# A change to a kernel

A Trainium2 kernel in raw Bass. Each change is traced through the code before it is run; then its result is given, and at the end why.

## The inputs

The reference program's inputs, by name, type and shape:

~~~text
L0_attn_x: float32 [4, 1024, 1024]
L0_attn_Wq: float32 [1024, 1024]
L0_attn_Wk: float32 [256, 1024]
L0_attn_Wv: float32 [256, 1024]
L0_attn_Wo: float32 [1024, 1024]
L0_ffn_in_gamma: float32 [1024]
L0_ffn_in_beta: float32 [1024]
L0_ffn_agg_w: float32 [1024, 1024]
L0_ffn_agg_b: float32 [1024]
L0_ffn_pn_gamma: float32 [1024]
L0_ffn_pn_beta: float32 [1024]
L0_ffn_d1_w: float32 [1024, 4096]
L0_ffn_d1_b: float32 [4096]
L0_ffn_d2_w: float32 [4096, 1024]
L0_ffn_d2_b: float32 [1024]
L0_ffn_bc_w: float32 [1024, 1024]
L0_ffn_bc_b: float32 [1024]
L0_ffn_gate_w: float32 [1024, 1024]
L0_ffn_gate_b: float32 [1024]
L0_ffn_out_gamma: float32 [1024]
L0_ffn_out_beta: float32 [1024]
~~~

## The kernel

This version passes the check below. Parts that the changes do not touch are left out, as marked.

~~~python
from contextlib import ExitStack
import concourse.bass as bass
from concourse import mybir
F32 = mybir.dt.float32
F32R = mybir.dt.float32r
ACT = mybir.ActivationFunctionType
ALU = mybir.AluOpType
AX = mybir.AxisListType
P = 128
B, T, C = 4, 1024, 1024
HEADS, KV, HS = 16, 4, 64
WINDOW, SINK = 512, 4
HID = 4096
KB = C // P
TB = T // P
HB = HID // P
BANK = 512
WB = WINDOW // P
PADDED = P + 4
# ... lines 20 to 27 left out
GROUP = HEADS // KV
UNITS = KV * TB
PT_SLOTS = 6
COLS = 32
# ... lines 32 to 34 left out
def after(n):
    return n + 1
# ... lines 37 to 45 left out
def ln_statistics(dve, ln, n, src, rows, st, mv):
    for half in range(2):
        last = dve.bn_stats(st[0:rows, half, :], src[:, half * BANK:(half + 1) * BANK])
# ... lines 49 to 51 left out
    dve.bn_aggr(mv[0:rows, :], st[0:rows, :, :]).then_inc(ln.var_done, 1)
def ln_rstd(pool, ln, n, mv, rstd, rows, eps, minus_half):
    pool.wait_ge(ln.var_done, n + 1)
    pool.tensor_tensor(rstd[0:rows, 1:2], mv[0:rows, 1:2], eps[0:rows, :], ALU.add).then_inc(ln.eps_added, 1)
# ... lines 56 to 77 left out
def taken_before(u):
    b, s = divmod(u, UNITS)
    whole = sum(taken_of(qb) for qb in range(TB))
    return (KV * b + s // TB) * whole + sum(taken_of(qb) for qb in range(s % TB))
def blocks_before(u):
    b, s = divmod(u, UNITS)
    whole = sum(blocks_of(qb) for qb in range(TB))
    return (KV * b + s // TB) * whole + sum(blocks_of(qb) for qb in range(s % TB))
# ... lines 86 to 93 left out
def unit_with_block(m):
    whole = sum(blocks_of(qb) for qb in range(TB))
    u, left = TB * (m // whole), m % whole
    while left >= blocks_of(u % TB):
# ... lines 98 to 103 stand in the diff
        return ctx.enter_context(nc.sbuf_tensor(name, shape, dt))
    def ps(name, cols):
        return ctx.enter_context(nc.psum_tensor(name, [P, cols], F32))
    def sem(name):
        return sems.enter_context(nc.semaphore(name))
    WIDTH = WIDE + SINK
    SINKS = 3 * GROUP * SINK
    x_hi, x_lo, w, ident, y = shared
    k_hi = sb("k_hi", [P, K_TILES, TB, PADDED], F32R)
    k_lo = sb("k_lo", [P, K_TILES, TB, PADDED], F32R)
    v = sb("v", [P, 3, TB, 2, HS])
    q = sb("q", [P, GROUP, T], F32R)
    q_hi, q_lo = q[:, 0:GROUP // 2, :], q[:, GROUP // 2:GROUP, :]
    probs = sb("probs", [P, 2 * GROUP, WIDTH])
    xn = [sb(f"xn{t}", [P, C])[:, :] for t in range(2)]
# ... lines 119 to 127 left out
    fw = [sb(f"fw{s}", [P, 4 * BANK]) for s in range(2)]
    rows = sb("rows", [P, BANK])
    small_rows = sb("small_rows", [P, C + 2 * P])
    thought = small_rows[0:B, 0:C]
    t_rows = small_rows[COLS:COLS + B, 0:C]
    bias_rows = small_rows[64:64 + B, 0:C]
    sink_rows = slice(64, 64 + SINKS)
    low_rows = slice(96, 96 + GROUP * SINK)
    v_raw = small_rows[:, C:C + 2 * P].rearrange("p (m n) -> p m n", m=2)
# ... lines 137 to 140 left out
    affine = sb("affine", [P, 4, KB])
    d1_bias = sb("d1_bias", [P, HB])
    h_pre = sb("h_pre", [P, HB, B])
    cols = sb("cols", [P, HB * B + COLS - B])
    cols_view = cols[:, 0:HB * B].rearrange("p (k b) -> p k b", b=B)
    probs_flat, pt_flat = probs[:, :, :].rearrange("p s n -> p (s n)"), pt[:, :, :, :].rearrange("p s h q -> p (s h q)")
    first_raw = [probs_flat[:, C * i:C * i + C] for i in range(5)]
    first_x = xn + [pt_flat[:, C * i:C * i + C] for i in range(3)]
    vec_rows = y[0][0:4 * KB + HB, 0:P]
    s_ps = [ps(f"s_ps{n}", 2 * BANK) for n in range(2)]
    t_ps = [ps(f"t_ps{n}", BANK) for n in range(2)]
    o_ps, j_ps = ps("o_ps", BANK), ps("j_ps", BANK)
    f_ps = o_ps
    f_cols = f_ps[:, :].rearrange("p (k n) -> p k n", n=64)[:, :, COLS:COLS + B]
    small_loaded, bias_loaded, last_loaded = sem("small_loaded"), sem("bias_loaded"), sem("last_loaded")
    x_loaded = [sem(f"x_loaded{s}") for s in range(2)]
    first_x_loaded = [sem(f"first_x{s}") for s in range(5)]
    first_raw_loaded = [sem(f"first_raw{s}") for s in range(5)]
    raw_loaded = [sem(f"raw_loaded{s}") for s in range(2)]
# ... lines 160 to 165 left out
    gate_high, gate_split, ahead_loaded = sem("gate_high"), sem("gate_split"), sem("ahead_loaded")
# ... lines 167 to 175 left out
    j_full, j_hi, j_taken = sem("j_full"), sem("j_hi"), sem("j_taken")
# ... lines 177 to 179 left out
    turned, pt_ready, pv_done, y_ready = sem("turned"), sem("pt_ready"), sem("pv_done"), sem("y_ready")
# ... lines 181 to 183 left out
    t_rows_ready, cols_scaled, cols_ready = sem("t_rows_ready"), sem("cols_scaled"), sem("cols_ready")
    hid_turned, hid_ready, gelu_done = sem("hid_turned"), sem("hid_ready"), sem("gelu_done")
    folded, biased, thought_ready = sem("folded"), sem("biased"), sem("thought_ready")
# ... lines 187 to 194 left out
    def fw_source(n):
# ... lines 196 to 200 left out
        if t < D1_TILES:
            return d1_view[t // KB, t % KB]
        return pairs_of[1][t - D1_TILES]
    TILES_AT = [{s: [] for s in range(UNITS)} for _ in range(B)]
    for b in range(B - 1):
        for t in range(D1_TILES):
            TILES_AT[b][2 + t].append(t)
        for t, s in enumerate((19, 20, 21, 22, 22, 23, 23, 24, 25, 26, 26, 27, 28, 29, 30, 31)):
            TILES_AT[b][s].append(D1_TILES + t)
    for t, s in enumerate((2, 3, 4, 5, 6, 7, 8, 9, 10, 10, 11, 11, 12, 12, 13, 14, 16, 17, 18, 19, 20, 20, 21, 21,
                           22, 22, 23, 23, 24, 24, 25, 26, 29, 29, 30, 30)):
        TILES_AT[B - 1][s].append(t)
# ... lines 213 to 218 stand in the diff
    STEPS = 3 * KB
    QUERIES = {0: (2, 0, 14), 1: (2, 14, STEPS), 2: (3, 0, 14), 3: (3, 14, STEPS),
               4: (4, 0, STEPS), 5: (5, 0, 14), 6: (5, 14, STEPS),
               8: (6, 0, STEPS), 9: (7, 0, 14), 10: (7, 14, STEPS),
# ... lines 223 to 255 left out
    ORDER = [("w", t, half) for t in FIRST[0:2] for half in range(2)]
# ... lines 257 to 271 left out
    NUMBER = {made: n for n, made in enumerate(ORDER)}
# ... lines 273 to 309 left out
    def sync(sp):
        def fw_load(n):
# ... lines 312 to 316 left out
            dst = fw[n % 2][:, :].rearrange("p (two n) -> p two n", two=2) if two else fw[n % 2][:, :]
            sp.dma_start(dst, fw_source(n)).then_inc(fw_loaded[n % 2], 16)
        def v_weights(slot):
            sp.wait_ge(w_stored[slot], 16 * (KV + 1))
# ... lines 321 to 326 left out
        def store_weights(t):
            slot = weight_slot(t)
            if t in FIRST:
                sp.wait_ge(j_taken, NUMBER["w", t, 1] + 1)
# ... lines 331 to 341 left out
        def wait_made(*made):
            sp.wait_ge(j_full, NUMBER[made] + 1)
        def store_y(u):
            b, s = divmod(u, UNITS)
            g, qb = unit_of(s)
            sp.wait_ge(y_ready, u + 1)
# ... lines 348 to 352 left out
        def load_gate(k):
            if k >= 2:
                sp.wait_ge(gate_split, k - 1)
# ... lines 356 to 358 left out
        def load_ahead():
            wait_made("q", B - 1, 4 * KV - 1)
            sp.wait_ge(xs_stored, 32 * TB * B)
            for t in range(2):
                for part in range(2):
                    sp.dma_start(w[:, t, part * C:part * C + C].bitcast(F32), XS[t, part, :, :]
                                 ).then_inc(ahead_loaded, 16)
# ... lines 366 to 368 left out
        sp.dma_start(thought, x[:, T - 1, :]).then_inc(last_loaded, 16)
        sp.dma_start(bias_rows, agg_b.partition_broadcast(B)).then_inc(bias_loaded, 16)
        for n, vec in enumerate((in_gamma, in_beta, pn_gamma, pn_beta)):
            sp.dma_start(vec_rows[KB * n:KB * n + KB, :], vec.rearrange("(k p) -> k p", p=P)).then_inc(small_loaded, 16)
        sp.dma_start(vec_rows[4 * KB:4 * KB + HB, :], d1_b.rearrange("(k p) -> k p", p=P)).then_inc(small_loaded, 16)
# ... lines 374 to 393 left out
        def store_x(b, t):
            if b:
                sp.wait_ge(x_taken, x_half(b, 2 * t + 1) + 1)
            else:
                sp.wait_ge(j_taken, NUMBER["x", 0, 2 * t + 1] + 1)
# ... lines 399 to 404 left out
        for b in range(B):
            for s in range(UNITS):
# ... lines 407 to 416 left out
                if b == 0:
                    if s == 1:
                        sp.wait_ge(thought_ready, 2)
# ... lines 420 to 426 left out
                if b == B - 1:
                    if s == 26:
                        load_ahead()
                    if s == FOLD_AT:
                        sp.wait_ge(thought_ready, 2 + 2 * B)
# ... lines 432 to 450 left out
        sp.wait_ge(thought_ready, 4 + 2 * B)
        for half in range(2):
            sp.dma_start(BC[:, half, :], t_rows).then_inc(bc_stored, 16)
        store_y(UNITS * B - 2)
    def gpsimd(pool):
# ... lines 456 to 494 left out
        def k_sinks(b, m):
            pool.wait_ge(j_taken, NUMBER["k", b, 2 * m] + 1)
# ... lines 497 to 500 left out
        def v_sinks(b):
            pool.wait_ge(j_taken, NUMBER["v", b, 0] + 1)
# ... lines 503 to 520 left out
        def merge_first(u):
# ... lines 522 to 524 left out
            pool.tensor_tensor(own, own, probs[:, slots, 0:P], ALU.add).then_inc(merged, 2)
# ... lines 526 to 572 left out
    def scalar(act):
# ... lines 574 to 576 left out
        def take_high(kind, b, n):
# ... lines 578 to 580 left out
            if kind == "w":
                if b < K0:
                    act.wait_ge(w_stored[weight_slot(b)], 16)
                dst, src = w[:, weight_slot(b), bass.ts(n, BANK)], bank
            elif kind == "x":
                t, half = divmod(n, 2)
                dst, src = x_hi[:, 4 * half:4 * half + 4, bass.ts(t, P)], bank.rearrange("p (k n) -> p k n", n=P)
            elif kind == "v":
                dst = v_parts(b, n)
                src = bank[:, KV * HS:2 * KV * HS].rearrange("p (m g d) -> p m g d", m=2, g=2)
            elif kind == "k":
                m, ch = divmod(n, 2)
                dst, src = k_hi[:, m, 4 * ch:4 * ch + 4, 0:P], bank.rearrange("p (k n) -> p k n", n=P)
            else:
                dst, src = q_hi[:, n % 2, bass.ts(n // 2 % 2, BANK)], bank
            act.activation(dst, src, ACT.Copy).then_inc(j_hi, 1)
        def turned_high(u, item, half):
            act.wait_ge(x_full, 2 * turned_no(item) + half + 1)
            if item[0] == "w":
                t = item[1]
                act.wait_ge(w_stored[weight_slot(t)], 16 * stores_before(t))
                dst, src = w[:, weight_slot(t), bass.ts(half, BANK)], x_bank(u, half)
            else:
# ... lines 604 to 606 left out
                dst = x_hi[:, 4 * half:4 * half + 4, bass.ts(t, P)]
                src = x_bank(u, half).rearrange("p (k n) -> p k n", n=P)
            act.activation(dst, src, ACT.Copy).then_inc(x_high, 1)
# ... lines 610 to 630 left out
        def step(b, s):
# ... lines 632 to 654 left out
            if b == B - 1:
                for k in GATE_AT.get(s, ()):
                    act.wait_ge(j_full, NUMBER["q", B - 1, 4 * KV - 1] + 1)
                    act.wait_ge(xs_stored, 32 * TB * B)
                    act.wait_ge(raw_gate_loaded[k % 2], 16 * (k // 2) + 16)
                    act.activation(x_hi[:, k, :], xn[k % 2], ACT.Copy).then_inc(gate_high, 1)
# ... lines 661 to 700 left out
    def tensor(pe):
        pe.wait_ge(ident_ready, 1)
        pe.wait_ge(fold_ready, 1)
        def turn_rows(n, blocks=range(KB)):
            if blocks[0] == 0:
                pe.wait_ge(t_rows_ready, n + 1)
                if n > 1:
                    pe.wait_ge(y_ready, UNITS * (n - 1) if n <= B else UNITS * (B - 1) + TURN_AT - 1)
# ... lines 709 to 720 left out
        def fold_rows(n):
            pe.wait_ge(rows_ready, n + 1)
            if 0 < n < 3 * B:
                pe.wait_ge(y_ready, UNITS * (n // 3) - 1)
            if n >= 3 * B:
                pe.wait_ge(y_ready, UNITS * (B - 1) + (FOLD_AT if n == 3 * B else BC_FOLD_AT) - 1)
# ... lines 727 to 729 left out
        def wait_bank(made):
            n = NUMBER[made]
            if n >= EARLY:
                pe.wait_ge(j_taken, n)
            elif n >= len(early_banks):
                pe.wait_ge(j_taken, n - len(early_banks) + 1)
# ... lines 736 to 773 left out
        def wait_x(b, n):
            if b:
                pe.wait_ge(x_taken, x_half(b, n) + 1)
            else:
                pe.wait_ge(j_taken, NUMBER["x", 0, n] + 1)
        def v_proj(b, t):
            wait_bank(("v", b, t))
            wait_x(b, 2 * t + 1)
            if t == 0 and b == 0:
                pe.wait_ge(j_taken, NUMBER["w", V0 + 1, 1] + 1)
            if t == 0 and b:
                for slot in range(2):
                    pe.wait_ge(w_loaded[slot], 16 * (KV + 1) * (b - 1) + 16)
# ... lines 787 to 793 left out
        def proj(kind, b, n, a, z):
            slot, ch = (n % 2, n // 2 % 2) if kind == "q" else (2, n % 2)
            if a == 0:
                wait_bank((kind, b, n))
                wait_x(b, TB * ch + TB - 1)
                t = 2 * (n // 4) + slot if kind == "q" else K0 + n // 2
                if b == 0 and t in FIRST:
                    pe.wait_ge(j_taken, NUMBER["w", t, 1] + 1)
                elif b == 0:
                    pe.wait_ge(x_taken, 2 * LATER_NO[t] + 2)
                elif kind == "q":
                    pe.wait_ge(w_loaded[slot], 16 * (KV + 1) * (b - 1) + 16 * (n // 4) + 32)
# ... lines 806 to 819 left out
        def scores(b, s, pair):
# ... lines 821 to 823 left out
            if u == 0:
                pe.wait_ge(j_taken, EARLY)
            elif s % 4 == 0:
                pe.wait_ge(j_taken, NUMBER["q", b, s // 2 + pair] + 1)
            if s % TB == 0 and g % 2 == 0 and pair == 0:
                pe.wait_ge(j_taken, NUMBER["k", b, g] + 1)
            if s % TB == 4 and g % 2 == 0 and pair == 0:
                pe.wait_ge(j_taken, NUMBER["k", b, g + 1] + 1)
            if s % TB == 1 and g % 2 == 0 and pair == 0:
                pe.wait_ge(k_sink_ready, 2 * b + g // 2 + 1)
            if u or pair:
                pe.wait_ge(masked, GROUP * u + 2 * pair)
            first, width = (qb - n + 1) * PADDED, width_of(qb)
            parts = 1 if width <= BANK else 2
# ... lines 838 to 873 left out
        def values(u):
# ... lines 875 to 877 left out
            if s == 0:
                pe.wait_ge(j_taken, NUMBER["v", b, TB - 1] + 1)
            if u:
                pe.wait_ge(y_ready, u)
# ... lines 882 to 885 left out
            if b == B - 1 and s + 1 == FOLD_AT:
                pe.wait_ge(biased, B)
            if b == B - 1 and s + 1 == TURN_AT:
                pe.wait_ge(cols_ready, 2 + B)
            if b == B - 1 and s + 1 == BC_FOLD_AT:
                pe.wait_ge(thought_ready, 4 + 2 * B)
            if last_step and b + 1 < B:
                pe.wait_ge(biased, b + 1)
# ... lines 894 to 913 left out
        def turn_hidden(b, s, half):
            pe.wait_ge(rows_ready, 1 + 3 * b + half + 1)
            pe.wait_ge(y_ready, UNITS * b + s - 1)
            for i in range(4):
                last = pe.transpose(f_ps[:, bass.ts(i, P)], rows[:, bass.ts(i, P)], ident[:, :])
            last.then_inc(hid_turned, 1)
        def ffn_step(b, s):
            if TILES_AT[b][s]:
                pe.wait_ge(y_ready, UNITS * b + s - 1)
            if s in HIDDEN_AT[b]:
                pe.wait_ge(hid_ready, 2 * b + HIDDEN_AT[b][s] + 1)
            for t in TILES_AT[b][s]:
                n = AGG_TILES + STEP_TILES * b + t
                first, last = t == TILES_AT[b][s][0], t == TILES_AT[b][s][-1]
                if t < D1_TILES:
                    if t == 0:
                        pe.wait_ge(cols_ready, 2 + b)
                    k = t % KB
                    ffn_tile(n, (k, k, k, k), first, last)
                else:
                    if t == D1_TILES:
                        pe.wait_ge(gelu_done, b + 1)
                    if t == STEP_TILES:
# ... lines 937 to 945 stand in the diff
                    turn_probs(u - 1, n)
            def fill(i):
# ... lines 948 to 953 stand in the diff
            if s == 1:
                turn_rows(1 + b, range(KB // 2))
            fill(0)
            if s == 1:
                turn_rows(1 + b, range(KB // 2, KB))
            if b == B - 1 and s == FOLD_AT:
# ... lines 960 to 963 left out
                fold_rows(1 + 3 * B)
            if s in HIDDEN_AT[b]:
                turn_hidden(b, s, HIDDEN_AT[b][s])
            ffn_step(b, s)
# ... lines 968 to 973 stand in the diff
                turn_later(u, turned_in(b, s))
            if u:
                values(u - 1)
            fill(3)
# ... lines 978 to 1000 left out
            square_tile(n, n, AGG_TILES)
            if n + 1 < AGG_TILES:
                proj("q", 0, 1, STEPS // 3 * n, STEPS // 3 * n + STEPS // 3)
# ... lines 1004 to 1009 stand in the diff
    def vector(dve):
        dve.memset(small_rows[:, :], 0.0).then_inc(rows_zeroed, 1)
        dve.wait_ge(ident_ready, 1)
        for ch in range(2):
            last = dve.tensor_reduce(
                fold[:, ch, :], ident[:, :].rearrange("p (k c n) -> p c n k", k=2, c=2)[:, ch, 0:B, :], AX.X, ALU.add)
        last.then_inc(fold_ready, 1)
        dve.tensor_reduce(own_pair[:, :], ident[0:SINKS, 0:SINKS].rearrange("p (c a n) -> p a c n", c=3, a=2),
                          AX.XY, ALU.add).then_inc(own_ready, 1)
        def scale_cols(gamma, n):
            dve.wait_ge(f_turned, n + 1)
            by, shift = (affine[:, m, :].unsqueeze(2).to_broadcast([P, KB, B]) for m in (gamma, gamma + 1))
# ... lines 1022 to 1028 stand in the diff
                out = dst[:, part] if carry is None else rows[COLS * ch:COLS * ch + B, :]
                last = dve.tensor_tensor(out, f_ps[COLS * ch:COLS * ch + B, :], bias_rows[:, part], ALU.add)
                if carry is None:
# ... lines 1032 to 1042 stand in the diff
            else:
                dve.wait_ge(first_x_loaded[t % 5], 16 * (t // 5) + 16)
            if t >= 2:
                dve.wait_ge(shift_ready, TB * b + t - 1)
# ... lines 1047 to 1050 left out
        def take_low(kind, b, n):
            made = (kind, b, n)
            bank = bank_of(made)
            dve.wait_ge(j_hi, NUMBER[made] + 1)
            if kind == "v":
                dst = v_parts(b, n)
                dve.tensor_tensor(dst, bank[:, 0:KV * HS].rearrange("p (m g d) -> p m g d", m=2, g=2), dst,
                                  ALU.add).then_inc(j_taken, 1)
                return
            if kind == "w":
                if b < K0:
                    dve.wait_ge(w_stored[weight_slot(b)], 16)
                dst, hi = w[:, weight_slot(b), C + BANK * n:C + BANK * n + BANK], w[:, weight_slot(b), bass.ts(n, BANK)]
                src = bank
            elif kind == "x":
                t, half = divmod(n, 2)
                at = (slice(None), slice(4 * half, 4 * half + 4), bass.ts(t, P))
                dst, hi, src = x_lo[at], x_hi[at], bank.rearrange("p (k n) -> p k n", n=P)
            elif kind == "k":
                m, ch = divmod(n, 2)
                at = (slice(None), m, slice(4 * ch, 4 * ch + 4), slice(0, P))
                dst, hi, src = k_lo[at], k_hi[at], bank.rearrange("p (k n) -> p k n", n=P)
            else:
                at = (slice(None), n % 2, bass.ts(n // 2 % 2, BANK))
                dst, hi, src = q_lo[at], q_hi[at], bank
            dve.tensor_tensor(dst, src, hi.bitcast(F32), ALU.subtract).then_inc(j_taken, 1)
        def turned_low(u, item, half):
            dve.wait_ge(x_high, 2 * turned_no(item) + half + 1)
            if item[0] == "w":
                t = item[1]
                dve.wait_ge(w_stored[weight_slot(t)], 16 * stores_before(t))
                dst = w[:, weight_slot(t), C + BANK * half:C + BANK * half + BANK]
                src, hi = x_bank(u, half), w[:, weight_slot(t), bass.ts(half, BANK)]
            else:
# ... lines 1085 to 1088 left out
                dst, src, hi = x_lo[at], x_bank(u, half).rearrange("p (k n) -> p k n", n=P), x_hi[at]
            dve.tensor_tensor(dst, src, hi.bitcast(F32), ALU.subtract).then_inc(x_taken, 1)
        def mask_scores(b, s, head):
# ... lines 1092 to 1094 left out
            parts = 1 if width <= BANK else 2
# ... lines 1096 to 1106 left out
        def invert(b, s, pair):
            u = UNITS * b + s
            part = slice(GROUP * (u % 2) + 2 * pair, GROUP * (u % 2) + 2 * pair + 2)
            dve.wait_ge(exp_done, GROUP * u + 2 * pair + 2)
            dve.reciprocal(inv_sum[:, part], row_sum[:, part]).then_inc(inv_ready, 1)
        def merge(b, s, head):
            slot = GROUP * (UNITS * b + s) % (2 * GROUP) + head
            own = probs[:, slot, WB * PADDED:WB * PADDED + P]
            dve.tensor_tensor(own, own, probs[:, slot, 0:P], ALU.add).then_inc(merged, 1)
        def divide(b, s, head):
# ... lines 1117 to 1119 left out
            part = slice(PADDED if is_merged(qb) else 0, width_of(qb))
# ... lines 1121 to 1133 left out
        def take_y(u):
# ... lines 1135 to 1137 left out
            dve.tensor_copy(y[u % 2][:, :], o_ps[:, 0:2 * P]).then_inc(y_ready, 1)
# ... lines 1139 to 1148 left out
        def add_hidden(b, half):
# ... lines 1150 to 1153 left out
            dve.tensor_tensor(h_pre[:, n:n + 16, :].rearrange("p (j i) r -> p j i r", i=4),
# ... lines 1155 to 1157 left out
                              ALU.add).then_inc(hid_ready, 1)
# ... lines 1159 to 1173 left out
        def think(b):
            n = Q_LNS + LNS * b + TB
            dve.wait_ge(thought_ready, 2 + 2 * b)
# ... lines 1177 to 1179 left out
        def apply_thought(b):
            ln_apply(dve, ln, Q_LNS + LNS * b + TB, t_rows, thought, mv[0], rstd[0], B
                     ).then_inc(t_rows_ready, 1)
        def step(b, s):
# ... lines 1184 to 1193 left out
            if s == 0:
                if b < 2:
                    dve.wait_ge(bias_loaded, 16 * b + 16)
                add_rows(b, thought, thought if b else None)
                think(b)
            if s == 1:
# ... lines 1200 to 1208 stand in the diff
                                ).then_inc(cols_ready, 1)
            if b == B - 1 and s == BC_FOLD_AT:
                dve.wait_ge(bias_loaded, 48)
                add_rows(1 + B, t_rows, None)
            if s in HIDDEN_AT[b]:
                add_hidden(b, HIDDEN_AT[b][s])
            if TILES_AT[b][s]:
# ... lines 1216 to 1221 stand in the diff
            take_place(1)
            if u and has_sink((u - 1) % TB):
                take_sinks(u - 1)
            divide_pair(b, s, 1)
# ... lines 1226 to 1236 left out
        def first_thought(n):
            ln_statistics(dve, ln, FIRST_LNS[n], thought, B, st[n], mv[n])
        def apply_first(n, dst, done):
            ln_apply(dve, ln, FIRST_LNS[n], dst, thought, mv[n], rstd[n], B).then_inc(done, 1)
# ... lines 1241 to 1271 left out
        dve.tensor_copy(d1_bias[:, :], f_ps[:, 4 * KB:4 * KB + HB]).then_inc(vec_ready, 1)
# ... lines 1273 to 1284 left out
        k = KB - 1
        dve.wait_ge(gate_high, KB)
        dve.wait_ge(xs_stored, 32 * TB * B)
        dve.tensor_tensor(x_lo[:, k, :], xn[k % 2], x_hi[:, k, :].bitcast(F32), ALU.subtract).then_inc(gate_split, 1)
        take_sinks(UNITS * B - 1)
        take_y(UNITS * B - 1)
    def first_over(eng):
        eng.wait_ge(pv_done, UNITS * B)
        eng.wait_ge(y_ready, UNITS * B)
        eng.wait_ge(pt_ready, taken_before(UNITS * B))
        eng.wait_ge(pt_split, 2 * packed_before(UNITS * B))
        eng.wait_ge(gate_split, KB)
        eng.wait_ge(bc_stored, 32)
        eng.wait_ge(ahead_loaded, 64)
    def gate_ready(pe):
        pe.wait_ge(gate_high, KB)
# ... lines 1301 to 1306 stand in the diff
    def sb(name, shape, dt=F32):
        return ctx.enter_context(nc.sbuf_tensor(name, shape, dt))
    def ps(name):
        return ctx.enter_context(nc.psum_tensor(name, [P, C], F32))
    def sem(name):
        return sems.enter_context(nc.semaphore(name))
    wo = sb("wo", [P, O_TILES, 2, KB, P], F32R)
    g_hi, g_lo, operands, ident, y = shared
    gate_bias, gamma, beta, bc = (sb(n, [P, C]) for n in ("gate_bias", "gamma", "beta", "bc"))
    xt = [sb(f"b_x{s}", [P, C]) for s in range(2)]
    xn = [sb(f"b_xn{s}", [P, C]) for s in range(2)]
    yt = [sb(f"b_y{s}", [P, C]) for s in range(2)]
    (x_hi, x_lo), (y_hi, y_lo) = [[operands[:, n, part * C:part * C + C].rearrange("p (k n) -> p k n", n=P)
                                   for n in range(2)] for part in range(2)], [
        operands[:, 2, part * C:part * C + C].rearrange("p (k n) -> p k n", n=P) for part in range(2)]
    a, res = sb("b_a", [P, C]), sb("b_res", [P, C])
    eps_x, eps_ffn, minus_half = sb("b_eps_x", [P, 1]), sb("b_eps_ffn", [P, 1]), sb("b_minus_half", [P, 1])
# ... lines 1324 to 1331 stand in the diff
    RAW = len(raw)
    raw_loaded = [sem(f"b_raw_loaded{s}") for s in range(RAW)]
    vec_loaded = sem("b_vec_loaded")
    bc_loaded = sem("b_bc_loaded")
    x_loaded = [sem(f"b_x_loaded{s}") for s in range(2)]
    y_loaded = [sem(f"b_y_loaded{s}") for s in range(2)]
    xs_loaded = [sem(f"b_xs_loaded{s}") for s in range(2)]
# ... lines 1339 to 1344 left out
    gate_done, out_done = sem("b_gate_done"), sem("b_out_done")
    z_ready, sig_ready, mixed, added = sem("b_z"), sem("b_sig"), sem("b_mixed"), sem("b_added")
    normed, scaled, shifted, sig2_ready = sem("b_normed"), sem("b_scaled"), sem("b_shifted"), sem("b_sig2")
    silu_done, gated, res_ready = sem("b_silu"), sem("b_gated"), sem("b_res_ready")
    def post_no(t):
        return 2 * t + 2 if follows(t, 1) else 2 * TILES - 1
# ... lines 1351 to 1359 left out
    GROUP = TB // 2
# ... lines 1361 to 1372 left out
    def follows(t, n):
        return not isinstance(t, int) or t + n < TILES
    def sync(sp):
        def load_split(t, s):
            for part, xs in enumerate((x_hi, x_lo)):
                sp.dma_start(xs[s][:, :, :].rearrange("p k n -> p (k n)").bitcast(F32),
                             xs_rows[bass.ds(2 * P * t + P * part, P), :]).then_inc(xs_loaded[s], 16)
        start_counted(sp, stored, *xs_loaded, *xs_loaded, dma=True)
        first_over(sp)
        for n in range(O_TILES):
# ... lines 1383 to 1393 left out
            if n == RAW - 1:
                for k in range(2):
                    sp.wait_ge(y_stored[k], 16 * B * KV * TB)
# ... lines 1397 to 1400 left out
        for dst, vec in ((gamma, out_gamma), (beta, out_beta)):
            sp.dma_start(dst[:, :], vec.partition_broadcast(P)).then_inc(vec_loaded, 16)
        sp.wait_ge(w_lo_ready, O_TILES)
        sp.dma_start(yt[1][:, :], y_rows[bass.ts(1, P), :]).then_inc(y_loaded[1], 16)
        def load_bc(group):
            if not isinstance(group, int) or group:
                sp.wait_ge(mixed, after(GROUP * group))
            sp.dma_start(bc[:, :], bc_rows[bass.ds(group, 1), :].rearrange("a c -> (a c)")
                         .partition_broadcast(P)).then_inc(bc_loaded, 16)
        def body(t, s, pair, group):
            if follows(t, 2):
                sp.wait_ge(gate_done, t + 1)
                load_split(t + 2, s)
                sp.wait_ge(y_lo_ready, after(t + 1))
                sp.dma_start(yt[s][:, :], y_rows[bass.ds(P * (t + 2), P), :]).then_inc(y_loaded[s], 16)
            sp.wait_ge(res_ready, after(t + 1))
# ... lines 1417 to 1419 left out
        def last_two():
            sp.wait_ge(res_ready, after(Z))
            sp.dma_start(out_flat[bass.ts(Z - 1, P), :], res[:, :]).then_inc(stored, 16)
            for half in range(2):
                sp.wait_ge(res_ready, after(Z + 1 + half))
                part = bass.ts(half, BANK)
                sp.dma_start(out_flat[bass.ts(Z, P), part], z_res[:, part]).then_inc(stored, 16)
# ... lines 1427 to 1440 left out
    def scalar(act):
# ... lines 1442 to 1444 left out
        def hi_part(dst, src, ready):
            act.activation(dst[:, :, :].rearrange("p k n -> p (k n)"), src[:, :], ACT.Copy).then_inc(ready, 1)
        act.wait_ge(y_loaded[0], 16)
        hi_part(y_hi, yt[0], y_hi_ready)
        def body(t, s, pair, group):
            act.wait_ge(z_ready, after(t + 1))
# ... lines 1451 to 1454 left out
            if follows(t, 1):
                act.wait_ge(y_loaded[1 - s], 16 * (pair + (s == 1)) + 16)
                act.wait_ge(out_done, t + 1)
                hi_part(y_hi, yt[1 - s], y_hi_ready)
        def last_two():
            act.wait_ge(z_ready, after(Z))
            act.activation(a[:, :], a[:, :], ACT.Sigmoid).then_inc(sig_ready, 1)
            act.wait_ge(y_loaded[1], 16 * (TILES // 2))
            act.wait_ge(gate_done, Z)
# ... lines 1464 to 1467 left out
            act.wait_ge(z_ready, after(Z + 1))
# ... lines 1469 to 1472 left out
    def tensor(pe):
        def products(out_, hi, lo, w_hi, w_lo, blocks=range(KB), halves=(0, 1)):
            for c in blocks:
                for lhs, rhs in ((hi, w_hi), (hi, w_lo), (lo, w_hi)):
                    for half in halves:
                        last = pe.matmul(out_[:, bass.ts(half, BANK)], lhs[:, c, :], rhs(c, half),
                                         start=(c == 0 and lhs is hi and rhs is w_hi),
                                         stop=(c == KB - 1 and lhs is lo))
            return last
        def gate_part(part):
            return lambda c, half: part[:, c, bass.ts(half, BANK)]
# ... lines 1484 to 1513 stand in the diff
            pe.wait_ge(y_lo_ready, after(Z + 1))
            for half in range(2):
                products(z_ps, z_hi, z_lo, parts[2], parts[3], halves=(half,)).then_inc(out_done, 1)
        tiles(pe, body, None, last_two)
    def vector(dve):
        start_counted(dve, res_ready, gated, y_lo_ready, mixed, z_ready)
# ... lines 1520 to 1528 left out
        def lo_part(dst, src, hi, hi_ready, n, ready):
            dve.wait_ge(hi_ready, n)
            dve.tensor_tensor(dst[:, :, :].rearrange("p k n -> p (k n)"), src[:, :],
                              hi[:, :, :].rearrange("p k n -> p (k n)").bitcast(F32),
# ... lines 1533 to 1535 left out
        def body(t, s, pair, group):
            dve.wait_ge(res_ready, after(t))
            dve.wait_ge(gate_done, t + 1)
            dve.tensor_tensor(a[:, :], gate_ps[s][:, :], gate_bias[:, :], ALU.add).then_inc(z_ready, 1)
            n = post_no(t)
            if follows(t, 1):
                dve.wait_ge(x_loaded[1 - s], 16 * (pair + (s == 1)) + 16)
# ... lines 1543 to 1549 left out
            dve.wait_ge(mixed, after(t + 1))
            dve.tensor_tensor(a[:, :], a[:, :], xn[s][:, :], ALU.add).then_inc(added, 1)
# ... lines 1552 to 1557 left out
            dve.tensor_tensor(a[:, :], a[:, :], beta[:, :], ALU.add).then_inc(shifted, 1)
# ... lines 1559 to 1562 left out
            dve.tensor_tensor(a[:, :], out_ps[:, :], a[:, :], ALU.mult).then_inc(gated, 1)
            if follows(t, 1):
                lo_part(y_lo, yt[1 - s], y_hi, y_hi_ready, t + 2, y_lo_ready)
            dve.wait_ge(gated, after(t + 1))
            dve.tensor_tensor(res[:, :], a[:, :], xt[s][:, :], ALU.add).then_inc(res_ready, 1)
        def last_two():
            t = Z - 1
            dve.wait_ge(res_ready, after(t))
            dve.wait_ge(gate_done, t + 1)
            dve.tensor_tensor(a[:, :], gate_ps[0][:, :], gate_bias[:, :], ALU.add).then_inc(z_ready, 1)
# ... lines 1573 to 1577 left out
            dve.wait_ge(mixed, after(t + 1))
            dve.tensor_tensor(a[:, :], a[:, :], xn[0][:, :], ALU.add).then_inc(added, 1)
# ... lines 1580 to 1586 left out
            dve.tensor_tensor(a[:, :], a[:, :], beta[:, :], ALU.add).then_inc(shifted, 1)
            dve.wait_ge(gate_done, Z + 1)
            dve.wait_ge(y_lo_ready, after(Z))
            dve.tensor_tensor(z_a[:, :], gate_ps[1][:, :], gate_bias[:, :], ALU.add).then_inc(z_ready, 1)
# ... lines 1591 to 1595 left out
            dve.wait_ge(mixed, after(Z + 1))
            dve.wait_ge(xn_ready, Z + 1)
            dve.tensor_tensor(z_a[:, :], z_a[:, :], xn[1][:, :], ALU.add).then_inc(added, 1)
# ... lines 1599 to 1603 left out
            dve.tensor_tensor(a[:, :], out_ps[:, :], a[:, :], ALU.mult).then_inc(gated, 1)
# ... lines 1605 to 1608 left out
            dve.tensor_tensor(z_a[:, :], z_a[:, :], beta[:, :], ALU.add).then_inc(shifted, 1)
            dve.wait_ge(gated, after(t + 1))
            dve.tensor_tensor(res[:, :], a[:, :], xt[0][:, :], ALU.add).then_inc(res_ready, 1)
            dve.wait_ge(sig2_ready, Z + 1)
            dve.tensor_tensor(z_a[:, :], z_a[:, :], z_res[:, :], ALU.mult).then_inc(silu_done, 1)
            for half in range(2):
                part = bass.ts(half, BANK)
                dve.wait_ge(silu_done, Z + 1)
                dve.wait_ge(out_done, Z + 1 + half)
                dve.tensor_tensor(z_a[:, part], z_ps[:, part], z_a[:, part], ALU.mult).then_inc(gated, 1)
                dve.wait_ge(gated, after(Z + 1 + half))
                dve.tensor_tensor(z_res[:, part], z_a[:, part], xt[1][:, part], ALU.add).then_inc(res_ready, 1)
        tiles(dve, body, None, last_two)
    return sync, gpsimd, scalar, tensor, vector
def program(nc, x, Wq, Wk, Wv, Wo, in_gamma, in_beta, agg_w, agg_b, pn_gamma, pn_beta, d1_w, d1_b, d2_w, d2_b,
            bc_w, bc_b, gate_w, gate_b, out_gamma, out_beta, out):
    WT = nc.dram_tensor("WT", (O0, P, 2 * C), F32, kind="Internal").ap()
    Y = nc.dram_tensor("Y", (B * TB, P, KB, P), F32, kind="Internal").ap()
    BC = nc.dram_tensor("BC", (B, 2, C), F32, kind="Internal").ap()
    XS = nc.dram_tensor("XS", (B * TB, 2, P, KB * P), F32, kind="Internal").ap()
    with ExitStack() as ctx:
        shared = [ctx.enter_context(nc.sbuf_tensor(name, shape, F32R))
                  for name, shape in (("x_hi", [P, KB, T]), ("x_lo", [P, KB, T]), ("w", [P, 3, 2 * C]))]
        shared.append(ctx.enter_context(nc.sbuf_tensor("ident", [P, P], F32)))
        shared.append([ctx.enter_context(nc.sbuf_tensor(f"y{n}", [P, 2 * P], F32)) for n in range(2)])
        y_stored = [ctx.enter_context(nc.semaphore(f"y_stored{n}")) for n in range(2)]
        with ExitStack() as first_memory:
            first, first_over, gate_ready = attend(
                nc, first_memory, ctx, shared, y_stored, WT, Y, BC, XS, x, gate_w, Wq, Wk, Wv, in_gamma, in_beta,
                agg_w, agg_b, pn_gamma, pn_beta, d1_w, d1_b, d2_w, d2_b, bc_w, bc_b)
        last = finish(nc, ctx, ctx, shared, first_over, gate_ready, y_stored, Wo, Y, BC, XS, x, gate_b, out_gamma,
                      out_beta, out)
# ... lines 1641 to 1666 left out
def kernel(**inputs):
# ... lines 1668 to 1673 left out
    for name in _INS:
        a = _np.ascontiguousarray(inputs[name])
        arrays[f"in_{name}_dram"] = a
        args.append(nc.dram_tensor(f"in_{name}_dram", a.shape, _mybir.dt.from_np(a.dtype), kind="ExternalInput").ap())
    for i, (shape, dtype) in enumerate(_OUTS):
        dt = _mybir.dt.from_np(_np.dtype(dtype))
        args.append(nc.dram_tensor(f"out_{i}_dram", shape, dt, kind="ExternalOutput").ap())
# ... lines 1681 to 1684 left out
~~~

## The check

Each version is built for the chip and then run in the instruction-level simulator with its race detector on. The run must end, and the outputs must be finite and agree with the reference within bounds. A version can fail by a data race, a semaphore race, a deadlock, NaN or inf, wrong values, a read of memory that it has not written, or a refusal by the build. The simulator fills memory that was never written with NaN and refuses most reads of bytes that still belong to an earlier tile. The race detector takes semaphore waits and drains, with what follows from them, as order. Queue order serves between TensorE's matmuls and transposes, except in the row-tile case below; on another engine it does not order a compute instruction's write after an earlier compute instruction's read, whatever the distance. It also counts as data races, when nothing orders them, two engines on one PSUM bank and 32-partition quadrant, reads included; two matmuls from different row tiles of one tiling mode into one bank and quadrant; and two Pool instructions in which different Q7 cores both read or both write the same 16 partitions, the cores being counted from each operand's start partition. A wait on an engine's compute instruction covers its earlier compute instructions. Most reads of SBUF or PSUM bytes last written under another tensor's name are refused, padding included.

## Change 1, to the kernel above

~~~diff
--- before.py
+++ after.py
@@ -98,6 +98,7 @@
         left -= blocks_of(u % TB)
         u += 1
     return u
+FIRST_GATE = 6
 def attend(nc, ctx, sems, shared, y_stored, WT, Y, BC, XS, x, gate_w, Wq, Wk, Wv, in_gamma, in_beta, agg_w, agg_b, pn_gamma, pn_beta, d1_w, d1_b, d2_w, d2_b,
            bc_w, bc_b):
     def sb(name, shape, dt=F32):
@@ -213,6 +214,7 @@
     HIDDEN_AT = [{2 + KB: 0, 2 + D1_TILES: 1}] * (B - 1) + [{2 + KB: 0, D1_TILES - 1: 1}]
     FOLD_AT, TURN_AT, BC_FOLD_AT = 27, 28, 31
     GATE_AT = {26: (0,), 27: (1, 2), 28: (3, 4), 29: (5,), 30: (6,), 31: (7,)}
+    FIRST_GATE_AT, LAST_GATE_AT, END_GATE = {28: (0,), 29: (1,), 30: (2,), 31: (4,)}, {30: (3,)}, (5,)
     LOAD_GATE_AT = {24: (0, 1), 27: (2,), 28: (3, 4), 29: (5,), 30: (6, 7)}
     def sums_before(b, s):
         return sum(1 for n in range(UNITS * b + s) if TILES_AT[n // UNITS][n % UNITS])
@@ -937,9 +939,20 @@
                         pe.wait_ge(cols_ready, 2 + B)
                     k = (t - D1_TILES) % D2_TILES
                     ffn_tile(n, (2 * k, 2 * k, 2 * k + 1, 2 * k + 1), first, last)
+        def gate_half(c):
+            if c == 0:
+                pe.wait_ge(ahead_loaded, 64)
+                pe.wait_ge(j_taken, NUMBER["q", B - 1, 4 * KV - 1] + 1)
+            pe.wait_ge(gate_high, c + 1)
+            pe.wait_ge(gate_split, c + 1)
+            hi, lo = [w[:, 0, C * part + P * c:C * part + P * c + P] for part in range(2)]
+            half = bass.ts(1, BANK)
+            for lhs, rhs in ((hi, x_hi), (hi, x_lo), (lo, x_hi)):
+                pe.matmul(j_ps[:, :], lhs, rhs[:, c, half], start=(c == 0 and lhs is hi and rhs is x_hi), stop=False)
         def step(b, s):
             u = UNITS * b + s
             turns = turns_of((u - 1) % TB) if u else 0
+            last_batch = b == B - 1
             found = places(b, s)
             def turn_two(i):
                 for n in range(i, min(i + 2, turns)):
@@ -948,6 +961,8 @@
                 if found[i]:
                     make(*found[i])
             scores(b, s, 0)
+            for c in FIRST_GATE_AT.get(s, ()) if last_batch else ():
+                gate_half(c)
             turn_two(0)
             if s == 0:
                 fold_rows(3 * b)
@@ -968,6 +983,8 @@
             scores(b, s, 1)
             turn_two(2)
             fill(1)
+            for c in LAST_GATE_AT.get(s, ()) if last_batch else ():
+                gate_half(c)
             turn_two(4)
             fill(2)
             if turned_in(b, s):
@@ -1004,6 +1021,8 @@
         for b in range(B):
             for s in range(UNITS):
                 step(b, s)
+        for c in END_GATE:
+            gate_half(c)
         for i in range(turns_of(TB - 1)):
             turn_probs(UNITS * B - 1, i)
         values(UNITS * B - 1)
@@ -1022,7 +1041,7 @@
             dve.tensor_tensor(cols_view[:, 0:KB, :], f_cols, by, ALU.mult).then_inc(cols_scaled, 1)
             dve.wait_ge(cols_scaled, n + 1)
             dve.tensor_tensor(cols_view[:, 0:KB, :], cols_view[:, 0:KB, :], shift, ALU.add).then_inc(cols_ready, 1)
-        def add_rows(n, dst, carry):
+        def add_rows(n, dst, carry, carry_on=True):
             dve.wait_ge(folded, n + 1)
             for ch in range(2):
                 part = bass.ts(ch, BANK)
@@ -1032,11 +1051,14 @@
                     last.then_inc(thought_ready, 1)
             if carry is not None:
                 last.then_inc(biased, 1)
-                dve.wait_ge(biased, n)
-                for ch in range(2):
-                    part = bass.ts(ch, BANK)
-                    dve.tensor_tensor(dst[:, part], carry[:, part], rows[COLS * ch:COLS * ch + B, :],
-                                      ALU.add).then_inc(thought_ready, 1)
+                if carry_on:
+                    add_carry(n, dst, carry)
+        def add_carry(n, dst, carry):
+            dve.wait_ge(biased, n)
+            for ch in range(2):
+                part = bass.ts(ch, BANK)
+                dve.tensor_tensor(dst[:, part], carry[:, part], rows[COLS * ch:COLS * ch + B, :],
+                                  ALU.add).then_inc(thought_ready, 1)
         def stats(b, t):
             if b:
                 dve.wait_ge(x_loaded[t % 2], 16 * (4 * (b - 1) + t // 2) + 16)
@@ -1200,9 +1222,7 @@
                 scale_cols(2, 1 + b)
             take_place(0)
             if b == B - 1 and s == FOLD_AT:
-                add_rows(B, thought, thought)
-                dve.wait_ge(thought_ready, 2 + 2 * B)
-                dve.tensor_copy(t_rows, thought).then_inc(t_rows_ready, 1)
+                add_rows(B, thought, thought, carry_on=False)
             if b == B - 1 and s == TURN_AT:
                 dve.wait_ge(f_turned, 2 + B)
                 dve.tensor_copy(cols_view[:, 0:KB, :], f_cols
@@ -1216,6 +1236,10 @@
                 add_sums(b, s)
             mask_scores(b, s, 2)
             mask_scores(b, s, 3)
+            if b == B - 1 and s == FOLD_AT:
+                add_carry(B, thought, thought)
+                dve.wait_ge(thought_ready, 2 + 2 * B)
+                dve.tensor_copy(t_rows, thought).then_inc(t_rows_ready, 1)
             if ahead is not None:
                 stats(b + 1, ahead)
             divide_pair(b, s, 0)
@@ -1301,6 +1325,7 @@
         pe.wait_ge(gate_split, KB)
         pe.wait_ge(ahead_loaded, 64)
         pe.wait_ge(masked, GROUP * UNITS * B)
+        pe.wait_ge(y_ready, UNITS * B)
     return (sync, gpsimd, scalar, tensor, vector), first_over, gate_ready
 def finish(nc, ctx, sems, shared, first_over, gate_ready, y_stored, Wo, Y, BC, XS, x, gate_b, out_gamma, out_beta, out):
     TILES = B * TB
@@ -1324,8 +1349,8 @@
     st = [sb(f"b_st{s}", [P, 2, 6]) for s in range(2)]
     mv = [sb(f"b_mv{s}", [P, 2]) for s in range(2)]
     rstd = [sb(f"b_rstd{s}", [P, 2]) for s in range(2)]
-    gate_ps = [ps(f"gate_ps{n}") for n in range(2)]
-    out_ps, turn_ps = ps("out_ps"), ps("turn_ps")
+    gate_1, out_ps, turn_ps, gate_0 = ps("gate_ps1"), ps("out_ps"), ps("turn_ps"), ps("gate_ps0")
+    gate_ps = [gate_0, gate_1]
     Z = TILES - 1
     z_a, z_res, z_hi, z_lo, z_ps = yt[0], xn[0], x_hi[0], x_lo[0], gate_ps[0]
     raw = [yt[1], a, res, xn[1], gamma, beta]
@@ -1484,30 +1509,33 @@
         def wo_part(part):
             return lambda c, half: wo[:, 4 * half:4 * half + 4, part, c, :]
         parts = [gate_part(g_hi), gate_part(g_lo), wo_part(0), wo_part(1)]
-        def gate(t, s, blocks=range(KB)):
-            return products(gate_ps[s], x_hi[s], x_lo[s], parts[0], parts[1], blocks)
+        def gate(s, blocks=range(KB), halves=(0, 1)):
+            return products(gate_ps[s], x_hi[s], x_lo[s], parts[0], parts[1], blocks, halves)
         gate_ready(pe)
-        first_blocks = {0: range(4), 2: range(4, 6), 4: range(6, 7), 6: range(7, KB)}
+        gate(1, range(KB // 2))
         for n in range(O_TILES):
-            if n in first_blocks:
-                last = gate(0, 0, first_blocks[n])
-            if n == 6:
-                last.then_inc(gate_done, 1)
             pe.wait_ge(raw_loaded[n % RAW], 16 * (n // RAW) + 16)
             if n >= 2:
                 pe.wait_ge(w_lo_ready, n - 1)
             for c in range(KB):
                 last = pe.transpose(wo_ps(n)[:, bass.ts(c, P)], raw[n % RAW][:, bass.ts(c, P)], ident[:, :])
             last.then_inc(wo_turned, 1)
+            if 1 <= n <= 4:
+                gate(0, range(2 * n - 2, 2 * n), (0,))
+            elif n == 5:
+                gate(0, range(FIRST_GATE, KB), (1,)).then_inc(gate_done, 1)
+            elif n == 6:
+                gate(1, range(KB // 2, KB // 2 + 1))
+        gate(1, range(KB // 2 + 1, KB)).then_inc(gate_done, 1)
         def body(t, s, pair, group):
-            if follows(t, 1):
-                pe.wait_ge(z_ready, after(t))
-                pe.wait_ge(xs_loaded[1 - s], 32 * (pair + (s == 1)) + 32)
-                gate(t + 1, 1 - s).then_inc(gate_done, 1)
             pe.wait_ge(w_lo_ready, O_TILES)
             pe.wait_ge(gated, after(t))
             pe.wait_ge(y_lo_ready, after(t + 1))
             products(out_ps, y_hi, y_lo, parts[2], parts[3]).then_inc(out_done, 1)
+            if follows(t, 2):
+                pe.wait_ge(z_ready, after(t + 1))
+                pe.wait_ge(xs_loaded[s], 32 * pair + 64)
+                gate(s).then_inc(gate_done, 1)
         def last_two():
             body(Z - 1, 0, Z // 2, None)
             pe.wait_ge(z_ready, after(Z))
~~~

### Trace

1. Hunks in order.
 - `FIRST_GATE = 6`.
 - Tables `FIRST_GATE_AT`, `LAST_GATE_AT`, `END_GATE`.
 - `gate_half(c)`: PE reads `w` slot 0, `x_hi`, `x_lo` and writes `j_ps`; it waits on `ahead_loaded`, `j_taken`, `gate_high`, `gate_split`.
 - Calls to it after `scores(b, s, 0)`, after `fill(1)` and after the last step.
 - `add_rows` gains `carry_on`; `add_carry` is split off, and at `FOLD_AT` the carry and the `t_rows` copy move behind `mask_scores(b, s, 3)`.
 - `gate_ready` gains `y_ready >= UNITS * B`.
 - PSUM order in `finish` becomes gate_ps1, out_ps, turn_ps, gate_ps0.
 - PE in `finish`: gate tiles 0 and 1 spread around the Wo transposes; `body` makes gate tile t+2 after the output products.

2. PSUM map. `attend` allocates s_ps0 (banks 0-1), s_ps1 (2-3), t_ps (4, 5), o_ps (6), j_ps (7). `finish` allocates after `first_memory` closes, two banks each: gate_1 0-1, out_ps 2-3, turn_ps 4-5, gate_0 6-7. Half 1 of gate_0 is bank 7, exactly `j_ps`, and half 0 is bank 6, the old `o_ps`. The carried partial sum is in the intended bytes.

3. Is tile 0's sum complete? In half 1, `gate_half` does c = 0 (step 28), 1 (29), 2 and 3 (30), 4 (31), 5 (end), then `gate(0, range(6, 8), (1,))`. In half 0, n = 1..4 gives blocks 0-1, 2-3, 4-5, 6-7. The operands agree: `w[:, 0, C*part + P*c ...]` is `operands[:, 0, ...]` block c, which `x_hi[0]`/`x_lo[0]` name, and `x_hi[:, c, half]` is `gate_part(g_hi)`. The three products match too. All eight blocks appear once per half.

4. Do the written-bits survive? `start` holds at c == 0 of half 1 on bank 7. Half 0's `start` clears bank 6 only; the Trainium skill's PSUM page gives the zero region as one 2 KiB bank by the quadrants written. gate(1) starts in banks 0-1. Nothing visible starts another group in bank 7, so blocks 6 and 7 add.

5. Does anything else use `j_ps` from step 28 on? `gate_half(0)` waits for `NUMBER["q", B-1, 15] + 1` in `j_taken`. ACT already overwrites `x_hi` after `j_full` of that q item, so projections reading `x_hi` are over by then. The FFN and fold work uses `f_ps = o_ps`. Left-out uses of `j_ps` cannot be ruled out, but no printed line shows one.

6. Can accumulation under the name gate_ps0 onto bytes written as `j_ps` be a refused read? A matmul has `gate_ps[0]` as destination only; its operands are `w` and `x_hi`/`x_lo`, which are shared and keep their names. DVE reads gate_ps[0] after `gate_done` 1. Half 0 was written under gate_ps0, and half 1 was rewritten in all 512 columns and 128 partitions by blocks 6 and 7 under gate_ps0. No explicit read meets the old name. Whether the implicit add counts as one is a residual risk.

7. Can the new waits stall? `gate_high`: k=0 at ACT step 26, k=1,2 at 27, k=3,4 at 28, k=5 at 29. PE needs k=0 at 28, 1 at 29, 2 and 3 at 30, 4 at 31, 5 after 31. Loads: k=3,4 in SP's step 28, k=4 waiting `gate_split` 3; k=5 in step 29 waiting 4. Each lies at least a step ahead of PE's need. `load_ahead` sits at SP's step 26 and waits only for q's `j_full` and `xs_stored`. Pool's step placement is left out, but its splits follow earlier highs and nothing visible ties them to later PE work. No cycle appears.

8. Is `gate_split >= c + 1` ambiguous, since DVE increments it too for k = 7? DVE waits `gate_high` 8; ACT's k=7 needs its load, which waits `gate_split` 6. So DVE's increment follows the sixth, and the largest new wait is 6. That closes the count question.

9. `add_carry` delayed. PE's `values` for unit 26 waits `biased` B; that increment stays in `add_rows`, before the masks of pair 1, so PE is not blocked. Does `rows` change before the carry reads it? The last batch has no tiles at 27 or 28, so `add_sums` does not run there. `biased` reaches 4 and `thought_ready` 10 = 2 + 2B. PE wants `t_rows_ready` only at step 28. SP waits for the thought at 27, yet masks 2 and 3 need only `scores(27, 1)`, which waits on nothing behind that wait.

10. Bank reuse in `finish`. gate(1) writes banks 0-1 once `masked` is full, closing the `s_ps` reads, and reads slot 1, covered by `ahead_loaded` 64. Banks 4-5: the last `values` follows the probability evacuations and `y_ready` follows it. Bank 6: `take_y` of the last unit is the new `y_ready` wait. Do `wo_ps` banks overlap gate_ps1? Its definition is left out, but the old body for t = 0 wrote gate_ps[1] before waiting `w_lo_ready, O_TILES`, while out_ps came after; that placement points to out_ps and turn_ps. gate_0 was written between transposes before.

11. `gate_done`: 1 at n = 5, after every tile 0 matmul (PE completes in order); 2 after gate(1, 5..7). gate(1) blocks are 0-3, 4, 5-7, complete.
 - t=0: tile 2 waits `z_ready` after(1), meaning gate_ps[0] has been read, and `xs_loaded[0]` 64; the old t=1 also used 64 for tile 2.
 - t=2: 96 for tile 4.
 - t=29, pair 14: 512 = 16 loads of 32 for tile 31.
 - t=30: `follows(30, 2)` is false. In total 32 increments, matching DVE's `gate_done, Z + 1`.

12. Does the loop cycle? SP's `load_split(2, 0)` waits `gate_done` 1, already given. SP's body 0 waits for `res_ready` of tile 0, which needs `out_done` 1, now issued before gate(2). DVE's tile 1 needs `gate_done` 2, issued before the loop. In `last_two`, ACT's overwrite of `z_hi` waits `gate_done` 31 (tile 30, made at t=28), and PE's z_ps products wait `z_ready` for tile 30. These stay ordered.

13. Weighing: no certain fault was found. The riskiest new access is the add into bank 7 under gate_ps0. The bank map and `start` only at c == 0 close its value; PE queue order closes its ordering. The forecast is a pass, with doubt left in naming on the implicit add and in Pool's unseen schedule.

Verdict before the run: it passes the check (chance of passing: 77 in 100).

### Result

The version read memory that it had not written, or went out of bounds.

~~~text
RuntimeError: Attempt to read data for psum tensor gate_ps0 (id: 10) accessed memory that's potentially conflicting with
  - j_ps (line 107, 
~~~

## Trying a fix

The message, cut after `j_ps (line 107, `, reports a read through `gate_ps0` (id 10) of bytes that conflict with `j_ps`; line 107 is likely the `ps` helper of `attend`. `gate_half` writes blocks 0 to 5 of half 1 into `j_ps`. Then `gate(0, range(FIRST_GATE, KB), (1,))` issues block 6 with `start` false, so the add reads the bank's old sum under `gate_ps0`. Step 6 left this implicit add as a doubt; it is a refused read. The repair can keep one tensor name over the whole sum. A `gate_ps0` allocated in `program`, with `o_ps` and `j_ps` as its halves, does so and keeps the split. The other printed gate sums start and end under one name.

~~~diff
--- before.py
+++ after.py
@@ -110,5 +110,5 @@
     WIDTH = WIDE + SINK
     SINKS = 3 * GROUP * SINK
-    x_hi, x_lo, w, ident, y = shared
+    x_hi, x_lo, w, ident, y, gate_0 = shared
     k_hi = sb("k_hi", [P, K_TILES, TB, PADDED], F32R)
     k_lo = sb("k_lo", [P, K_TILES, TB, PADDED], F32R)
@@ -151,5 +151,5 @@
     s_ps = [ps(f"s_ps{n}", 2 * BANK) for n in range(2)]
     t_ps = [ps(f"t_ps{n}", BANK) for n in range(2)]
-    o_ps, j_ps = ps("o_ps", BANK), ps("j_ps", BANK)
+    o_ps, j_ps = gate_0[:, 0:BANK], gate_0[:, BANK:2 * BANK]
     f_ps = o_ps
     f_cols = f_ps[:, :].rearrange("p (k n) -> p k n", n=64)[:, :, COLS:COLS + B]
@@ -1337,5 +1337,5 @@
         return sems.enter_context(nc.semaphore(name))
     wo = sb("wo", [P, O_TILES, 2, KB, P], F32R)
-    g_hi, g_lo, operands, ident, y = shared
+    g_hi, g_lo, operands, ident, y, gate_0 = shared
     gate_bias, gamma, beta, bc = (sb(n, [P, C]) for n in ("gate_bias", "gamma", "beta", "bc"))
     xt = [sb(f"b_x{s}", [P, C]) for s in range(2)]
@@ -1350,5 +1350,5 @@
     mv = [sb(f"b_mv{s}", [P, 2]) for s in range(2)]
     rstd = [sb(f"b_rstd{s}", [P, 2]) for s in range(2)]
-    gate_1, out_ps, turn_ps, gate_0 = ps("gate_ps1"), ps("out_ps"), ps("turn_ps"), ps("gate_ps0")
+    gate_1, out_ps, turn_ps = ps("gate_ps1"), ps("out_ps"), ps("turn_ps")
     gate_ps = [gate_0, gate_1]
     Z = TILES - 1
@@ -1660,4 +1660,5 @@
         shared.append(ctx.enter_context(nc.sbuf_tensor("ident", [P, P], F32)))
         shared.append([ctx.enter_context(nc.sbuf_tensor(f"y{n}", [P, 2 * P], F32)) for n in range(2)])
+        shared.append(ctx.enter_context(nc.psum_tensor("gate_ps0", [P, C], F32)))
         y_stored = [ctx.enter_context(nc.semaphore(f"y_stored{n}")) for n in range(2)]
         with ExitStack() as first_memory:
~~~

Block 6 now adds to bytes written under its own tensor's name. The shared tensor takes banks 0-1, `s_ps` 2-5 and `t_ps` 6-7, so all 8 banks are used once; in `finish`, `gate_ps1`, `out_ps` and `turn_ps` still reuse `s_ps` and `t_ps` as before. The risks are a left-out use that needs `o_ps` or `j_ps` as a tensor rather than a view, and a later race that the refusal hid. A pass is likely. Chance of passing: 84 in 100.

The patched version passed the check.

The run confirms that one name for the whole half 1 sum satisfies the check, and that views serve for `o_ps` and `j_ps`; the patched version was not run on a chip. The patch only quiets the check: the matmuls, their `start` flags and the waits stay the same, on other banks. It adds no wait and gives up no part of the change, only the separate tensor names. Line 107 is the `nc.psum_tensor` line of the `ps` helper: it is line 106 before the change, and `FIRST_GATE = 6` adds one line above it.

## Why change 1 failed

The deciding rule is the check's: most reads of SBUF or PSUM bytes last written under another tensor's name are refused. An accumulating matmul counts as such a read, although its PSUM operand is only a destination.

The Trainium skill's PSUM page says that the written-bits belong to physical PSUM and that aliasing tensors share them, so a chip should add correctly here; a chip was not run.

Before the change, `gate(0, 0, first_blocks[n])` began both halves under `gate_ps0`, with `start` at c = 0.

On a chip. Only the checker objects to this; by the code and the pages no harm to the result on a chip follows (not run).

The trace in hindsight. Step 6 met the exact place and left it as a doubt. Its "half 1 was rewritten in all 512 columns and 128 partitions by blocks 6 and 7" holds for the later DVE read, but not for the add of block 6, which needs the old contents. Step 4 had said "blocks 6 and 7 add", and step 2 had put that half on the bank of `j_ps`. Those two facts with the check's name rule gave the refusal, yet step 13 still forecast a pass.

Step 11 says that 512 is "16 loads of 32" for tile 31. Slot 1 loads tiles 3, 5, ..., 31 in the loop, which is 15 loads or 480; the other 32 likely come from `start_counted(sp, stored, *xs_loaded, *xs_loaded, dma=True)`, which names each semaphore twice. The wait still fits, and the patched version passed with it.

To carry over. When a change carries a PSUM partial sum from one phase to the next, check that the first matmul with `start=False` in the new phase names the same tensor that the earlier matmuls wrote; the simulator counts the add as a read, even when the banks coincide.
